# A change to a kernel

A Trainium2 kernel in raw Bass. Each change is traced through the code before it is run; then its result is given, and at the end why.

## The inputs

From the reference program:

~~~python
kernel_name = 'mk_cond_resid_d4_seqx_r4_aca9e0'
~~~

The reference program's inputs, by name, type and shape:

~~~text
x: float32 [64, 64, 512]
itok_B_1_198: int32 [64]
itok_B_0_7: int32 [64]
fside_8xS_0: float32 [8, 64]
L0_cond_weights: float32 [200, 64, 64]
L1_cond_weights: float32 [8, 64, 64]
L2_cond_weights: float32 [8, 64, 64]
L3_cond_Wg: float32 [512, 2048]
L3_cond_Wu: float32 [512, 2048]
L3_cond_Wd: float32 [2048, 512]
L3_cond_Ag: float32 [8, 512, 16]
L3_cond_Bg: float32 [8, 16, 2048]
L3_cond_Au: float32 [8, 512, 16]
L3_cond_Bu: float32 [8, 16, 2048]
L3_cond_Ad: float32 [8, 2048, 16]
L3_cond_Bd: float32 [8, 16, 512]
~~~

## The kernel

This version passes the check below. Parts that the changes do not touch are left out, as marked.

~~~python
from contextlib import ExitStack
import concourse.bass as bass
from concourse import mybir
F32 = mybir.dt.float32
F32R = mybir.dt.float32r
I32 = mybir.dt.int32
U32 = mybir.dt.uint32
ALU = mybir.AluOpType
ACT = mybir.ActivationFunctionType
P = 128
SAMPLES, C, T = 64, 64, 512
ADAPTERS, RANK = 8, 16
HIDDEN = 2048
KC = T // P
BLOCKS = HIDDEN // P
PAIRS = SAMPLES // 2
QUARTERS = 4
QP = PAIRS // QUARTERS
TP = QP // 2
TOK = TP * P
SUPER = BLOCKS // 2
UNITS = BLOCKS + 1
A11, S1, A12, S2, A22_T3, S3, A22 = range(7)
S4 = A22_T3
KH = 2 * TOK
WH = 2 * P
DOWN_COLS = T + P
# ... lines 28 to 30 left out
TURNS_FROM = 5
WARM_UP = (10, 14, 10)
SUBJECTS = 200
# ... lines 34 to 40 stand in the diff
    with ExitStack() as ctx:
        def sb(name, shape, dt=F32):
            return ctx.enter_context(nc.sbuf_tensor(name, shape, dt))
        def bank(name):
            return ctx.enter_context(nc.psum_tensor(name, [P, 512], F32))
        def sem(name):
            return ctx.enter_context(nc.semaphore(name))
        xo_hi = sb("xo_hi", [P, 7, KH], F32R)
        xo_lo = sb("xo_lo", [P, 7, KH], F32R)
        acc = sb("acc", [P, 2, QP, T])
        u = sb("u", [P, 2, 2 * TOK], F32R)
        vacc = sb("vacc", [P, 2, TOK])
# ... lines 53 to 55 left out
        wd_raw = sb("wd_raw", [P, 2, DOWN_COLS])
# ... lines 57 to 59 left out
        g0 = sb("g0", [P, TOK])
        g1 = sb("g1", [P, TOK])
        up0 = sb("up0", [P, TOK])
        up1 = sb("up1", [P, TOK])
# ... lines 64 to 66 left out
        st_lo = sb("st_lo", [P, 7, WH])
        st_a21 = sb("st_a21", [P, WH])
# ... lines 69 to 75 left out
        pattern = sb("pattern", [P, 2, 4 * RANK])
        sel = sb("sel", [P, TP, 2, 2, 4 * RANK], F32R)
        ints = sb("ints", [P, 2, SAMPLES], I32)
        adf = sb("adf", [P, SAMPLES])
        pair_ad = sb("pair_ad", [P, PAIRS])
# ... lines 81 to 88 stand in the diff
        r_int = sb("r_int", [P, RANK], I32)
        r_int2 = sb("r_int2", [P, RANK], I32)
        idx_w = sb("idx_w", [P, PAIRS, 2], I32)
        idx_b = sb("idx_b", [P, PAIRS], I32)
        table = sb("table", [P, 8])
        px = bank("px")
        py = bank("py")
        pz = bank("pz")
        pd = [bank(f"pd{i}") for i in range(4)]
        pv = bank("pv")
        def four(ap):
            return ap.rearrange("p (j n) -> p j n", j=TP)
# ... lines 101 to 104 left out
        ea_four = [four(acc[:, 1, t, :]) for t in range(2)]
        eb_four = [four(acc[:, 1, 2 + t, :]) for t in range(2)]
        f_four = [four(acc[:, 1, 4 + t, :]) for t in range(2)]
# ... lines 108 to 116 stand in the diff
        layer_banks = pd + [px, py, pv, pz]
        turn_banks = [py, pv, py, pv]
        ints_in = sem("ints_in")
        bias_in = sem("bias_in")
        e0_in = sem("e0_in")
# ... lines 122 to 124 left out
        e_out = sem("e_out")
        oe_in = [sem(f"oe_in{i}") for i in range(2)]
# ... lines 127 to 131 left out
        bias_done = sem("bias_done")
        b_hi_done = sem("b_hi_done")
        b_lo_done = sem("b_lo_done")
# ... lines 135 to 146 stand in the diff
        o_a1_done = sem("o_a1_done")
        o_a2_kept = sem("o_a2_kept")
        o_s1_sum = sem("o_s1_sum")
        o_s2_sum = sem("o_s2_sum")
        o_s3_sum = sem("o_s3_sum")
        o_s4_sum = sem("o_s4_sum")
        o_hi = [sem(f"o_hi{k}") for k in range(7)]
        o_done = [sem(f"o_done{k}") for k in range(7)]
# ... lines 155 to 174 left out
        w_done = [sem(f"w_done{g}") for g in range(4)]
# ... lines 176 to 187 left out
        s1_kept = sem("s1_kept")
# ... lines 189 to 201 left out
        down_add = sem("down_add")
        ua_hi_done = sem("ua_hi_done")
        ua_done = sem("ua_done")
        sel_done = sem("sel_done")
        sel_mm = sem("sel_mm")
# ... lines 207 to 267 left out
        def _(sp):
            def load_x(q, t):
                src = x[16 * q + 8 * t:16 * q + 8 * t + 8].rearrange("(q s) c t -> (s c) q t", s=2)
                sp.dma_start(acc[:, q % 2, TP * t:TP * (t + 1), :], src).then_inc(x_in[q % 2][t], 16)
            def load_weights(n):
# ... lines 273 to 278 stand in the diff
                sp.dma_start(wd_raw[:, n % 2, :], w_dn[n % BLOCKS]).then_inc(dn_in[n % 2], 16)
            def load_b(k):
                slots, cols = piece(k)
                for before in range(k):
                    if set(range(7)[piece(before)[0]]) & set(range(7)[slots]):
                        sp.wait_ge(b_out[before], piece_out(before))
                sp.dma_start(st_lo[:, slots, :].rearrange("p g n -> p (g n)"), b_rows[:, cols]
                             ).then_inc(b_in[k], 16)
# ... lines 287 to 300 left out
            def store_last_pairs():
                q = QUARTERS - 1
                for p in range(TP, QP):
                    first = 2 * (QP * q + p)
                    sp.wait_ge(y_add, q * QP + p + 1)
                    sp.dma_start(out[first:first + 2].rearrange("s c t -> (s c) t"), acc[:, q % 2, p, :]
                                 ).then_inc(y_out[q % 2][1], 16)
            def store_y(q, t):
                first = 16 * q + 8 * t
# ... lines 310 to 329 stand in the diff
            store_b(0)
            load_b(1)
            sp.wait_ge(o_done[S4], 1)
            load_down(0)
            load_down(1)
            for q, b in units():
# ... lines 336 to 357 left out
                if (q, b) == (0, BDN_AT - 1):
                    for half in range(2):
                        sp.wait_ge(xops_out[half], TP * 64)
                    sp.dma_start(st_lo[:, 0:2, :].rearrange("p k n -> p (k n)"), bd_rows).then_inc(bdn_in, 16)
# ... lines 362 to 364 left out
                if b == BLOCKS - 1 and q + 1 < QUARTERS:
                    for half in range(2):
# ... lines 367 to 381 stand in the diff
                for half in range(2):
                    sp.wait_ge(y_out[half][t], (1 + TP if t and half == (QUARTERS - 1) % 2 else 2) * 16)
            for k in range(PIECES):
                sp.wait_ge(b_out[k], piece_out(k))
            sp.wait_ge(e_out, 2 * 16)
        @block.gpsimd
        def _(gp):
            chain = [0]
            def link(ins):
                chain[0] += 1
                ins.then_inc(pool_step, 1)
                gp.wait_ge(pool_step, chain[0])
            def gather_rows(dst, rows_of, rows, semaphore):
                gp.indirect_dma_start(out=dst, out_offset=None, in_=rows_of,
                                      in_offset=bass.IndirectOffsetOnAxis(ap=rows.bitcast(U32), axis=0)
                                      ).then_inc(semaphore, 16)
# ... lines 398 to 408 left out
            def low(dst, src_raw, src_hi):
                return gp.tensor_tensor(dst, src_raw, src_hi, ALU.subtract)
            gp.iota(p_int[:, 0:1], [[0, 1]], base=0, channel_multiplier=1).then_inc(consts, 1)
            gp.iota(r_int[:, :], [[1, RANK]], base=P, channel_multiplier=-1).then_inc(consts, 1)
            link(gp.memset(ident[:, :], 0.0))
            gp.affine_select(out=ident[:, :], in_=ident[:, :], compare_op=ALU.not_equal, fill=1.0, base=0,
                             pattern=[[-1, P]], channel_multiplier=1).then_inc(consts, 1)
            gp.wait_ge(idx_done, 1)
# ... lines 417 to 433 stand in the diff
                low(part(st_lo[:, slots, :]), st_lo[:, slots, :], part(st_hi[:, slots, :])).then_inc(b_lo_done, 1)
            def down_low(n):
                gp.wait_ge(dn_hi_done, n + 1)
                low(wd_lo[:, n % 2, :], wd_raw[:, n % 2, :], wd_hi[:, n % 2, :]).then_inc(dn_done, 1)
            def h_low(q, b, t):
                gp.wait_ge(h_hi_done[t], blocks_done(q, b))
                low(h_lo[:, t, b % 2, :], (g1 if t else g0)[:, :], h_hi[:, t, b % 2, :]).then_inc(h_lo_done[t], 1)
# ... lines 441 to 475 left out
        def _(act):
            def copy(dst, src):
                return act.activation(dst, src, ACT.Copy)
            def weights_high(n, g):
                lo, hi = GROUPS[g]
                act.wait_ge(t_done, 4 * n + (1, 3, 2, 4)[g])
                src = w_raw[:, :, g, :] if g < 3 else w_raw[:, 1:2, 3, :]
                copy(wg_hi[:, lo:hi, :], src).then_inc(w_hi_done[g], 1)
            def down_high(n):
                act.wait_ge(dn_in[n % 2], (n // 2 + 1) * 16)
                copy(wd_hi[:, n % 2, :], wd_raw[:, n % 2, :]).then_inc(dn_hi_done, 1)
            def b_high(k):
                slots, _ = piece(k)
                act.wait_ge(b_in[k], 16)
                copy(part(st_hi[:, slots, :]), st_lo[:, slots, :]).then_inc(b_hi_done, 1)
            def add_bias(dst, psum, pair):
# ... lines 492 to 522 stand in the diff
                    act.wait_ge(bdown_mm, q * QP + TP * t)
                copy(v_parts(q, t)[0], vacc[:, t, :]).then_inc(v_hi_done, 1)
            def ua_high(q, t, m):
                src = ((g0, up0), (g1, up1))[t][m]
                if q:
                    act.wait_ge(down_mm, 5 * (phase(q - 1, SUPER - 1, t) + 1))
# ... lines 529 to 537 left out
            for q, b in units():
                n = unit(q, b)
                last = n + 1 == QUARTERS * UNITS
# ... lines 541 to 558 left out
                copy(g0[:, :], px[:, :]).then_inc(s1_kept, 1)
                act.wait_ge(p5_mm, n + 1)
                if b == 0:
                    act.wait_ge(ua_done, 4 * q + 4)
# ... lines 563 to 574 stand in the diff
                    if turns(q, j) > 1:
                        for half in range(2):
# ... lines 577 to 648 left out
        def _(dve):
            chain = [0]
            def link(ins):
                chain[0] += 1
                ins.then_inc(dve_step, 1)
                dve.wait_ge(dve_step, chain[0])
            def gather_numbers():
# ... lines 656 to 660 left out
                for s in range(2):
                    rows = slice(s * C, (s + 1) * C)
# ... lines 663 to 666 left out
                dve.tensor_scalar(idx_w[:, :, 0], pair_su[:, :], float(C), p_f[:, 5:6], ALU.mult, ALU.add)
                dve.tensor_scalar(idx_w[:, :, 1], pair_ad[:, :], float(C), p_f[:, 6:7], ALU.mult, ALU.add
                                  ).then_inc(idx_done, 1)
            def block_numbers():
# ... lines 671 to 695 stand in the diff
                    for term in (part, part + 2):
                        dve.tensor_scalar(pattern[:, part, term * RANK:(term + 1) * RANK], r_int2[:, :],
                                          0.0, None, ALU.is_equal)
                link(dve.tensor_scalar(onehot[:, :], adf[:, :], p_f[:, 0:1], None, ALU.is_equal))
            def sums(n):
                raw_w, to = (lambda g: w_raw[:, 0, g, :]), (lambda g: w_raw[:, 1, g, :])
                dve.wait_ge(raw_in, (n + 1) * 16)
                dve.tensor_tensor(to(0), raw_w(3), raw_w(0), ALU.subtract).then_inc(t_done, 1)
                dve.tensor_tensor(to(2), raw_w(2), raw_w(3), ALU.subtract).then_inc(t_done, 1)
                dve.wait_ge(t_done, 4 * n + 1)
                dve.tensor_tensor(to(1), raw_w(2), to(0), ALU.subtract).then_inc(t_done, 1)
                dve.wait_ge(t_done, 4 * n + 3)
                dve.tensor_tensor(to(3), raw_w(1), to(1), ALU.subtract).then_inc(t_done, 1)
            def weights_low(n, g):
                lo, hi = GROUPS[g]
                src = w_raw[:, :, g, :] if g < 3 else w_raw[:, 1:2, 3, :]
                dve.wait_ge(w_hi_done[g], n + 1)
                dve.tensor_tensor(wg_lo[:, lo:hi, :], src, wg_hi[:, lo:hi, :], ALU.subtract).then_inc(w_done[g], 1)
            def b_low(k):
                slots, _ = piece(k)
# ... lines 716 to 732 stand in the diff
            dve.tensor_scalar(p_int[:, 2:3], p0, 63, None, ALU.bitwise_and)
            link(dve.tensor_scalar(p_int[:, 5:6], p0, 6, None, ALU.logical_shift_right))
# ... lines 735 to 757 stand in the diff
                    xo_lo[:, A11:A12 + 1:2, :].rearrange("p k (c n) -> p k c n", c=2)[:, :, :, j * P:(j + 1) * P],
                    pd[j][:, :].rearrange("p (k c n) -> p k c n", k=2, c=2),
# ... lines 760 to 799 stand in the diff
                dve.wait_ge(turn_kept, g)
                dve.tensor_tensor(a(S1), st_a21[:, :], a(A22), ALU.add).then_inc(s1_summed, 1)
                dve.tensor_tensor(a(S3), a(A11), st_a21[:, :], ALU.subtract)
                dve.wait_ge(s1_summed, g)
                dve.tensor_tensor(a(S2), a(S1), a(A11), ALU.subtract).then_inc(s2_summed, 1)
                dve.wait_ge(s2_summed, g)
                dve.tensor_tensor(a(S4), a(A12), a(S2), ALU.subtract).then_inc(turn_summed, 1)
# ... lines 807 to 810 left out
            def add_down(q, m, t):
                d = phase(q, m, t)
                for r, j in enumerate(order(d)):
                    dve.wait_ge(down_mm, 5 * d + r + 1)
                    if j == 4:
                        if m == 0:
                            ins = dve.tensor_copy(vacc[:, t, :], pv[:, :])
                        else:
                            ins = dve.tensor_tensor(vacc[:, t, :], pv[:, :], vacc[:, t, :], ALU.add)
                    else:
                        dst = acc[:, q % 2, TP * t + j, :]
                        ins = dve.tensor_tensor(dst, pd[j][:, :], dst, ALU.add)
# ... lines 823 to 825 left out
            def v_mask(q, t):
                first = 2 * (q * QP + TP * t)
                dve.wait_ge(down_add, added(phase(q, SUPER - 1, t), 4))
                v3 = vacc[:, t, :].rearrange("p (s c) -> p s c", c=C)
                dve.tensor_tensor(
                    v3, v3, onehot[:, first:first + 2 * TP].unsqueeze(2).to_broadcast([P, 2 * TP, C]),
                    ALU.mult).then_inc(v_masked, 1)
            def v_low(q, t):
# ... lines 834 to 841 stand in the diff
            def ua_low(q, t, m, nth):
# ... lines 843 to 858 stand in the diff
                    dve.tensor_tensor(
                        u[:, m, t * TOK:(t + 1) * TOK].rearrange("p (j s c) -> p j s c", j=TP, s=2),
# ... lines 861 to 871 stand in the diff
                if b == -1 and q:
# ... lines 873 to 879 stand in the diff
                    e = made(q, i)
                    dve.wait_ge(e_mm, e)
                    if e > 1:
                        dve.wait_ge(layer_mm, e - 1)
# ... lines 884 to 890 stand in the diff
                    token_low(q, parts_at(q, b))
                dve.wait_ge(p7_mm, n + 1)
                dve.wait_ge(s5_kept, n + 1)
                dve.tensor_tensor(up1[:, :], px[:, :], up1[:, :], ALU.add).then_inc(u3_done, 1)
# ... lines 895 to 900 left out
                if b >= 0:
# ... lines 902 to 906 left out
                    dve.tensor_tensor(up1[:, :], pz[:, :], up1[:, :], ALU.add).then_inc(c22_done, 1)
# ... lines 908 to 911 left out
                    dve.tensor_tensor(g1[:, :], g1[:, :], up1[:, :], ALU.mult).then_inc(h_done[1], 1)
                    if not last:
# ... lines 914 to 926 stand in the diff
                    if last:
                        v_low(q, phase_at[2])
                if b == BLOCKS - 1 and q + 1 < QUARTERS:
# ... lines 930 to 935 left out
        def _(pe):
# ... lines 937 to 955 left out
            def warm_up(count):
                for _ in range(count):
                    pe.matmul(px[:, 0:P], ident[:, :], ident[:, :], start=True, stop=True)
            def turn(par, t, j, psum):
                for c in range(KC):
                    ins = pe.transpose(psum[:, c * P:(c + 1) * P], acc[:, par, TP * t + j, c * P:(c + 1) * P],
                                       ident[:, :])
                return ins
# ... lines 964 to 996 left out
            def select(q, t):
                pe.wait_ge(ua_done, 4 * q + 2 * (t + 1))
                for j in range(TP):
                    pe.wait_ge(sel_done, q * QP + TP * t + j + 1)
                    for m, psum in enumerate(((py, pz), (pd[0], pd[1]))[t]):
                        for part, ua in enumerate((h_hi, h_lo)):
                            ins = pe.matmul(psum[:, j * P:(j + 1) * P],
                                            sel[:, j, part].rearrange("p s e -> p (s e)"),
                                            ua[:, t, m, j * P:(j + 1) * P], start=(part == 0), stop=(part == 1))
                    ins.then_inc(sel_mm, 1)
            def finish(q, t):
                pe.wait_ge(v_done, 2 * q + t + 1)
                vs = v_parts(q, t)
                for j in range(TP):
                    cols = slice(j * P, (j + 1) * P)
                    if t and q + 1 < QUARTERS:
                        pe.wait_ge(y_add, q * QP + j + 1)
                    elif t:
                        pe.wait_ge(down_add, added(phase(q, SUPER - 1, 1), j))
                    elif q + 1 == QUARTERS and j == TP - 1:
                        pe.wait_ge(y_add, q * QP + 1)
                    for i, (vp, w) in enumerate(((vs[0], bdn_hi), (vs[0], bdn_lo), (vs[1], bdn_hi))):
                        ins = pe.matmul(finish_bank(q, t, j)[:, :], vp[:, cols], w[:, :], start=(i == 0), stop=(i == 2))
                    ins.then_inc(bdown_mm, 1)
            pe.wait_ge(consts, 3)
            warm_up(WARM_UP[0])
            pe.wait_ge(e0_in, 2 * 16)
            pe.wait_ge(e2_done, 1)
# ... lines 1025 to 1062 stand in the diff
            for q, b in units():
                n = unit(q, b)
                i = pair_at(q, b)
                j = turn_at(q, b)
                adapters = b == -1
                first = n == 0
                pe.wait_ge(w_done[0], n + 1)
# ... lines 1070 to 1083 stand in the diff
                    pe.wait_ge(u_done, 4 * q + 1)
                elif n:
                    pe.wait_ge(c12_done, n)
                else:
                    pe.wait_ge(o_a2_kept, TP)
# ... lines 1089 to 1132 left out
                if b == 0:
                    if q:
                        pe.wait_ge(y_add, (q - 1) * QP + TP)
                    select(q, 1)
                pe.wait_ge(s5_kept, n + 1)
                if adapters:
                    tokens_ready(q, S4)
                ins = product(py, S4, False, True)
# ... lines 1141 to 1149 stand in the diff
                    pe.wait_ge(u_done, 4 * q + 4)
                    lora(pz, b, 1, 1, start=True).then_inc(lora22_mm, 1)
                pe.wait_ge(w_done[3], n + 1)
                pe.wait_ge(u3_done, n + 1)
                if adapters:
                    tokens_ready(q, A22)
                ins = product(px, A22, False, True)
                if not adapters:
# ... lines 1158 to 1163 stand in the diff
                if b == 0 and q:
                    pe.wait_ge(u_done, 4 * q + 4)
                    finish(q - 1, 1)
# ... lines 1167 to 1174 left out
def kernel(x, itok_B_1_198, itok_B_0_7, fside_8xS_0, L0_cond_weights, L1_cond_weights, L2_cond_weights,
# ... lines 1176 to 1180 left out
    def a(v):
        return np.asarray(v)
# ... lines 1183 to 1191 left out
    def adapters_out(w):
        return a(w).reshape(P, BLOCKS, 1, P)
    def in_half(w, s):
        rows = np.zeros((w.shape[0], C, 2, C), w.dtype)
# ... lines 1196 to 1211 stand in the diff
            [a(L3_cond_Wd).reshape(BLOCKS, P, T),
             a(L3_cond_Ad).reshape(ADAPTERS, BLOCKS, P, RANK).transpose(1, 2, 0, 3).reshape(BLOCKS, P, P)], axis=2),
        "b_rows": np.concatenate([adapters_out(L3_cond_Bg), adapters_out(L3_cond_Bu)], axis=2).reshape(P, -1),
        "bd_rows": a(L3_cond_Bd).reshape(P, T),
    }
    arrays = {name: np.ascontiguousarray(v) for name, v in arrays.items()}
    nc = bacc.Bacc("TRN2", target_bir_lowering=False, num_devices=1)
    t = {name: nc.dram_tensor(name, v.shape, mybir.dt.from_np(v.dtype), kind="ExternalInput").ap()
# ... lines 1220 to 1225 stand in the diff
~~~

## The check

Each version is built for the chip and then run in the instruction-level simulator with its race detector on. The run must end, and the outputs must be finite and agree with the reference within bounds. A version can fail by a data race, a semaphore race, a deadlock, NaN or inf, wrong values, a read of memory that it has not written, or a refusal by the build. The simulator fills memory that was never written with NaN and refuses most reads of bytes that still belong to an earlier tile. The race detector takes semaphore waits and drains, with what follows from them, as order. Queue order serves between TensorE's matmuls and transposes, except in the row-tile case below; on another engine it does not order a compute instruction's write after an earlier compute instruction's read, whatever the distance. It also counts as data races, when nothing orders them, two engines on one PSUM bank and 32-partition quadrant, reads included; two matmuls from different row tiles of one tiling mode into one bank and quadrant; and two Pool instructions in which different Q7 cores both read or both write the same 16 partitions, the cores being counted from each operand's start partition. A wait on an engine's compute instruction covers its earlier compute instructions. Most reads of SBUF or PSUM bytes last written under another tensor's name are refused, padding included.

## Change 1, to the kernel above

~~~diff
--- before.py
+++ after.py
@@ -34,7 +34,7 @@
 BW = 4 * P
 PIECES = SUPER - 1
 BDN_AT = 14
-def cond_resid_kernel(nc, x, subject, adapter, w0_rows, w1_pairs, w2_rows, bias_t, w_gu, w_dn, b_rows, bd_rows, out):
+def cond_resid_kernel(nc, x, subject, adapter, w0_rows, w1_pairs, w2_rows, bias_pairs, w_gu, w_dn, b_rows, bd_rows, out):
     b_table = [nc.dram_tensor(f"b_table{m}", (2 * P, BW), F32).ap() for m in range(SUPER)]
     e_table = nc.dram_tensor("e_table", (2 * ADAPTERS * C, P), F32).ap()
     xops = nc.dram_tensor("xops", (2, 7, P, KH), F32).ap()
@@ -81,8 +81,6 @@
         pair_su = sb("pair_su", [P, PAIRS])
         onehot = sb("onehot", [P, SAMPLES])
         bias = sb("bias", [P, PAIRS])
-        bias_n = sb("bias_n", [P, PAIRS])
-        bias_src = sb("bias_src", [P, ADAPTERS])
         p_int = sb("p_int", [P, 8], I32)
         p_f = sb("p_f", [P, 8])
         half_mask = sb("half_mask", [P, 2])
@@ -108,9 +106,16 @@
         w1_four = four(acc[:, 1, 6, :])
         w2_four = four(acc[:, 1, 7, 0:TP * C])
         e2_four = four(acc[:, 1, 7, TP * C:2 * TP * C])
-        es_four = vacc[:, :, :].rearrange("p a n -> p (a n)")[:, 0:3 * TP * C].rearrange("p (j n) -> p j n", j=TP)
-        eye_two = up1[:, 0:C]
-        a2_raw = [acc[:, 1, i, :] for i in (0, 1, 6, 7)]
+        vacc_all = vacc[:, :, :].rearrange("p a n -> p (a n)")
+        es_four = four(vacc_all[:, 0:3 * TP * C])
+        bias_src = vacc_all[:, 3 * TP * C:3 * TP * C + P]
+        eye_two = st_a21[:, 0:C]
+        eq_first = four(st_a21[:, C:2 * C])
+        eq_row = st_a21[:, 2 * C:2 * C + PAIRS]
+        pick = [a[:, :].rearrange("p (j n) -> p j n", j=TP) for a in (g0, g1, up0, up1)] \
+            + [four(wd_raw[:, i, 0:T]) for i in range(2)] \
+            + [four(st_lo[:, 4:6, :].rearrange("p k n -> p (k n)")), four(g0[:, :])]
+        a2_raw = [acc[:, 1, i:i + 2, :].rearrange("p a n -> p (a n)") for i in (0, 6)]
         s_raw = {S1: acc[:, 1, 2:4, :].rearrange("p a n -> p (a n)"), S2: acc[:, 1, 4:6, :].rearrange("p a n -> p (a n)"),
                  S3: vacc[:, :, :].rearrange("p a n -> p (a n)"),
                  S4: wd_raw[:, :, :].rearrange("p a n -> p (a n)")[:, 0:KH]}
@@ -135,12 +140,16 @@
         bdn_hi_done = sem("bdn_hi_done")
         bdn_done = sem("bdn_done")
         e2_done = sem("e2_done")
+        eq_done = sem("eq_done")
+        bias_mm = sem("bias_mm")
+        pick_made = sem("pick_made")
+        pick_mm = sem("pick_mm")
+        eb_done = sem("eb_done")
         oe_mm = sem("oe_mm")
         oe_add = sem("oe_add")
         of_mm = sem("of_mm")
         of_add = sem("of_add")
         o_layer_mm = sem("o_layer_mm")
-        o_layer_v = sem("o_layer_v")
         o_layer_a = sem("o_layer_a")
         o_turn = sem("o_turn")
         o_a1_hi = sem("o_a1_hi")
@@ -273,6 +282,10 @@
                 b = n % UNITS - 1
                 sp.dma_start(w_raw[:, 0, :, :].rearrange("p g n -> p (g n)"), w_gu[b if b >= 0 else BLOCKS]
                              ).then_inc(raw_in, 16)
+            def next_weights(n):
+                for g in range(4):
+                    sp.wait_ge(w_done[g], n + 2)
+                load_weights(n + 2)
             def load_down(n):
                 if n >= 2:
                     sp.wait_ge(dn_done, n - 1)
@@ -310,20 +323,19 @@
                 sp.wait_ge(y_add, q * QP + TP * (t + 1))
                 sp.dma_start(out[first:first + 8].rearrange("(q s) c t -> (s c) q t", s=2),
                              acc[:, q % 2, TP * t:TP * (t + 1), :]).then_inc(y_out[q % 2][t], 16)
-            sp.dma_start(w1_four, w1_pairs.rearrange("j p n -> p j n")).then_inc(e0_in, 16)
-            sp.dma_start(w2_four, w2_rows.rearrange("(j p) n -> p j n", p=P)).then_inc(e0_in, 16)
             sp.dma_start(ints[:, 0, :], subject.partition_broadcast(P)).then_inc(ints_in, 16)
             sp.dma_start(ints[:, 1, :], adapter.partition_broadcast(P)).then_inc(ints_in, 16)
+            sp.dma_start(w2_four, w2_rows.rearrange("p (j n) -> p j n", j=TP)).then_inc(e0_in, 16)
+            sp.dma_start(w1_four, w1_pairs.rearrange("p (j n) -> p j n", j=TP)).then_inc(e0_in, 16)
+            sp.dma_start(bias_src, bias_pairs).then_inc(bias_in, 16)
             load_x(0, 0)
             load_weights(0)
-            for s in range(2):
-                sp.dma_start(bias_src[s * C:(s + 1) * C, :], bias_t).then_inc(bias_in, 16)
+            load_x(0, 1)
+            load_b(0)
             sp.wait_ge(oe_add, 1)
             for s in range(2):
                 sp.dma_start(e_table[s * ADAPTERS * C:(s + 1) * ADAPTERS * C].rearrange("(j p) n -> p j n", p=P),
                              es_four[:, :, (1 - s) * C:(1 - s) * C + P]).then_inc(e_out, 16)
-            load_x(0, 1)
-            load_b(0)
             for g in range(4):
                 sp.wait_ge(w_done[g], 1)
             load_weights(1)
@@ -367,15 +379,15 @@
                         sp.wait_ge(xops_out[half], TP * (q + 1) * 64)
                     for done, k in ((p1_mm, A11), (p5_mm, S1), (p6_mm, S2), (p2_mm, A12), (p7_mm, S3), (p3_mm, S4),
                                     (p4_mm, A22)):
+                        if k == A22:
+                            next_weights(n)
                         sp.wait_ge(done, n + 1)
                         for g, xo in enumerate((xo_hi, xo_lo)):
                             sp.dma_start(raw(xo[:, k, :]), xops[g, k]).then_inc(xop_in[k], 16)
                     load_down(blocks_done(q, b))
                     load_down(blocks_done(q, b) + 1)
-                if n + 2 < QUARTERS * UNITS:
-                    for g in range(4):
-                        sp.wait_ge(w_done[g], n + 2)
-                    load_weights(n + 2)
+                elif n + 2 < QUARTERS * UNITS:
+                    next_weights(n)
             store_y(QUARTERS - 1, 0)
             store_last_pairs()
             for t in range(2):
@@ -417,17 +429,11 @@
             for t in range(2):
                 for j in range(TP):
                     gather_rows(ea_four[t][:, j, :], w0_rows, idx_w[:, TP * t + j, 0:1], oe_in[t])
-                if t == 0:
-                    gp.wait_ge(e_out, 2 * 16)
-                for j in range(TP):
-                    gather_rows(eb_four[t][:, j, :], e_table, idx_w[:, TP * t + j, 1:2], oe_in[t])
-            for k in (S2, S4):
-                gp.wait_ge(o_hi[k], 1)
-                low(xo_lo[:, k, :], s_raw[k], xo_hi[:, k, :]).then_inc(o_done[k], 1)
             gp.wait_ge(idx_b_done, 1)
             gp.wait_ge(b_out[0], piece_out(0))
             for t in range(2):
                 gather_b(0, 0, t)
+            gp.wait_ge(e_out, 2 * 16)
             def b_low(k):
                 slots, _ = piece(k)
                 gp.wait_ge(b_hi_done, k + 1)
@@ -492,31 +498,28 @@
                 return act.activation(dst, psum, ACT.Identity, bias=bias[:, pair:pair + 1])
             act.wait_ge(consts, 3)
             act.activation(table[:, :], ident[:, 0:8], ACT.Silu)
+            act.wait_ge(bias_mm, 1)
+            copy(bias[:, :], py[:, 0:PAIRS]).then_inc(bias_done, 1)
             for g in (0, 2, 1, 3):
                 weights_high(0, g)
+            b_high(0)
             act.wait_ge(bias_done, 1)
-            for p in (1, 3):
-                act.wait_ge(o_layer_mm, p + 1)
-                add_bias(acc[:, 0, p, :], layer_banks[p][:, :], p).then_inc(o_layer_a, 1)
-            for j in range(TP):
-                act.wait_ge(o_turn, j + 1)
-                copy(xo_hi[:, A11:A12 + 1:2, :].rearrange("p k (c n) -> p k c n", c=2)[:, :, :, j * P:(j + 1) * P],
-                     pd[j][:, :].rearrange("p (k c n) -> p k c n", k=2, c=2)).then_inc(o_a1_hi, 1)
-            b_high(0)
-            for p in (5, 7):
-                act.wait_ge(o_layer_mm, p + 1)
-                add_bias(acc[:, 0, p, :], layer_banks[p][:, :], p).then_inc(o_layer_a, 1)
-            for j in range(TP):
-                act.wait_ge(o_turn, TP + j + 1)
-                copy(a2_raw[j], turn_banks[j][:, :]).then_inc(o_a2_kept, 1)
+            for t in range(2):
+                for p in range(TP * t, TP * (t + 1)):
+                    act.wait_ge(o_layer_mm, p + 1)
+                    add_bias(acc[:, 0, p, :], layer_banks[p][:, :], p).then_inc(o_layer_a, 1)
+                for j in range(TP):
+                    act.wait_ge(o_turn, TP * t + j + 1)
+                    if t == 0:
+                        copy(xo_hi[:, A11:A12 + 1:2, :].rearrange("p k (c n) -> p k c n", c=2)[:, :, :, j * P:(j + 1) * P],
+                             pd[j][:, :].rearrange("p (k c n) -> p k c n", k=2, c=2)).then_inc(o_a1_hi, 1)
+                    else:
+                        copy(acc[:, 1, :, j * P:(j + 1) * P].rearrange("p (k c) n -> p k c n", c=2)[:, 0:4:3],
+                             turn_banks[j][:, :].rearrange("p (k c n) -> p k c n", k=2, c=2)).then_inc(o_a2_kept, 1)
             for k, summed in ((S1, o_s1_sum), (S2, o_s2_sum), (S3, o_s3_sum), (S4, o_s4_sum)):
-                act.wait_ge(summed, TP)
+                act.wait_ge(summed, 2 if k == S1 else TP)
                 copy(xo_hi[:, k, :], s_raw[k]).then_inc(o_hi[k], 1)
-            act.wait_ge(o_a2_kept, TP)
-            for j in range(TP):
-                ins = copy(xo_hi[:, A22, :].rearrange("p (c n) -> p c n", c=2)[:, :, j * P:(j + 1) * P],
-                           a2_raw[j][:, WH:2 * WH].rearrange("p (c n) -> p c n", c=2))
-            ins.then_inc(o_hi[A22], 1)
+            copy(xo_hi[:, A22, :], a2_raw[1]).then_inc(o_hi[A22], 1)
             def v_high(q, t):
                 act.wait_ge(v_masked, 2 * q + t + 1)
                 if q + 1 < QUARTERS:
@@ -563,12 +566,14 @@
                 elif n:
                     act.wait_ge(h_done[1], blocks_done(q, b - 1))
                 copy(up1[:, :], py[:, :]).then_inc(s5_kept, 1)
-                if not last:
+                if not last and b > 0:
                     weights_high(n + 1, 0)
                 act.wait_ge(p6_mm, n + 1)
                 if b != 0 and n:
                     act.wait_ge(h_done[0], blocks_done(q, b - 1))
                 copy(up0[:, :], px[:, :]).then_inc(s2_kept, 1)
+                if not last and b <= 0:
+                    weights_high(n + 1, 0)
                 j = turn_at(q, b)
                 if j is not None:
                     act.wait_ge(turn_mm, turns(q, j))
@@ -671,25 +676,23 @@
                 dve.tensor_scalar(p_int[:, 1:2], p0, 4, None, ALU.logical_shift_right)
                 dve.tensor_scalar(p_int[:, 3:4], p0, 5, 1, ALU.logical_shift_right, ALU.bitwise_and)
                 dve.tensor_scalar(r_int2[:, :], r_int[:, :], 15, None, ALU.bitwise_and)
-                dve.tensor_copy(adf[:, :], ints[:, 1, :])
                 link(dve.tensor_scalar(p_int[:, 4:5], p0, 15, None, ALU.bitwise_and))
                 dve.tensor_copy(p_f[:, 0:1], p_int[:, 1:2])
                 link(dve.tensor_scalar(p_f[:, 2:3], p_int[:, 3:4], float(P), None, ALU.mult))
                 link(dve.tensor_tensor(p_f[:, 3:4], p_f[:, 2:3], p_int[:, 4:5], ALU.add))
                 dve.tensor_scalar(idx_b[:, :], pair_ad[:, :], float(RANK), p_f[:, 3:4], ALU.mult, ALU.add
                                   ).then_inc(idx_b_done, 1)
-            def bias_table():
-                dve.wait_ge(bias_in, 2 * 16)
-                for a in range(ADAPTERS):
-                    ins = dve.tensor_scalar((bias_n if a else bias)[:, :], pair_ad[:, :], float(a),
-                                            bias_src[:, a:a + 1], ALU.is_equal, ALU.mult)
-                    link(ins)
-                    if a:
-                        ins = dve.tensor_tensor(bias[:, :], bias[:, :], bias_n[:, :], ALU.add)
-                        if a + 1 < ADAPTERS:
-                            link(ins)
-                ins.then_inc(bias_done, 1)
-                dve.wait_ge(bias_done, 1)
+            def picks(p):
+                dve.tensor_tensor(
+                    pick[p].rearrange("p j (s c) -> p j s c", s=2),
+                    eq_first[:, :, 2 * p:2 * p + 2].unsqueeze(3).to_broadcast([P, TP, 2, C]),
+                    eye_two.unsqueeze(1).unsqueeze(1).to_broadcast([P, TP, 2, C]), ALU.mult).then_inc(pick_made, 1)
+            def picked(t):
+                dve.wait_ge(pick_mm, t + 1)
+                dve.tensor_tensor(
+                    eb_four[t].rearrange("p j (s d) -> p j s d", s=2),
+                    four((pz, px)[t][:, 0:TP * C]).unsqueeze(2).to_broadcast([P, TP, 2, C]),
+                    half_mask[:, :].unsqueeze(1).unsqueeze(3).to_broadcast([P, TP, 2, C]), ALU.mult).then_inc(eb_done, 1)
             def tables():
                 link(dve.memset(pattern[:, :, :], 0.0))
                 for part in range(2):
@@ -716,17 +719,26 @@
                 dve.wait_ge(b_hi_done, k + 1)
                 dve.tensor_tensor(part(st_lo[:, slots, :]), st_lo[:, slots, :], part(st_hi[:, slots, :]), ALU.subtract
                                   ).then_inc(b_lo_done, 1)
-            def o_layer(p):
-                dve.wait_ge(o_layer_mm, p + 1)
-                dve.tensor_scalar(acc[:, 0, p, :], layer_banks[p][:, :], bias[:, p:p + 1], None, ALU.add
-                                  ).then_inc(o_layer_v, 1)
             def o_combine(t):
                 dve.wait_ge(of_mm, t + 1)
-                dve.tensor_tensor(f_four[t], four((pv, pz)[t][:, :]), eb_four[t], ALU.add).then_inc(of_add, 1)
-            def of_pair(k, j):
-                return s_raw[k].rearrange("p (c n) -> p c n", c=2)[:, :, j * P:(j + 1) * P]
+                dve.tensor_tensor(f_four[t], four((pv, py)[t][:, :]), eb_four[t], ALU.add).then_inc(of_add, 1)
+            def of_pair(ap, j):
+                return ap.rearrange("p (c n) -> p c n", c=2)[:, :, j * P:(j + 1) * P]
+            def o_low(k, src):
+                dve.wait_ge(o_hi[k], 1)
+                dve.tensor_tensor(xo_lo[:, k, :], src, xo_hi[:, k, :], ALU.subtract).then_inc(o_done[k], 1)
             def chunks(ap):
                 return ap.rearrange("p (c n) -> p c n", c=2)
+            def selectors(q, t):
+                for j in range(TP):
+                    p = q * QP + TP * t + j
+                    if p >= TP:
+                        dve.wait_ge(sel_mm, p - TP + 1)
+                    dve.tensor_tensor(
+                        sel[:, j],
+                        pattern[:, :, :].unsqueeze(2).to_broadcast([P, 2, 2, 4 * RANK]),
+                        onehot[:, 2 * p:2 * p + 2].unsqueeze(1).unsqueeze(3).to_broadcast([P, 2, 2, 4 * RANK]),
+                        ALU.mult).then_inc(sel_done, 1)
             dve.memset(es_four, 0.0)
             dve.wait_ge(consts, 2)
             p0 = p_int[:, 0:1]
@@ -735,23 +747,38 @@
             link(dve.tensor_copy(half_mask[:, 1:2], p_int[:, 5:6]))
             link(dve.tensor_scalar(half_mask[:, 0:1], half_mask[:, 1:2], -1.0, 1.0, ALU.mult, ALU.add))
             gather_numbers()
+            dve.tensor_copy(adf[:, :], ints[:, 1, :])
             dve.wait_ge(consts, 3)
             link(dve.tensor_tensor(eye_two, ident[:, 0:C], ident[:, C:2 * C], ALU.add))
             dve.wait_ge(e0_in, 2 * 16)
             dve.tensor_tensor(e2_four, w2_four, eye_two.unsqueeze(1).to_broadcast([P, TP, C]), ALU.add
                               ).then_inc(e2_done, 1)
+            dve.tensor_scalar(eq_row, pair_ad[:, :], p_f[:, 1:2], None, ALU.is_equal).then_inc(eq_done, 1)
+            for j in range(TP):
+                ins = dve.tensor_scalar(eq_first[:, j, :], adf[:, 0:2 * QP], p_f[:, 4:5], float(2 * j),
+                                        ALU.subtract, ALU.is_equal)
+            link(ins)
+            for p in range(TP):
+                picks(p)
             dve.wait_ge(e2_done, 1)
             dve.wait_ge(oe_mm, 1)
             dve.tensor_tensor(es_four[:, :, C:2 * C], four(pv[:, 0:TP * C]), e2_four, ALU.add).then_inc(oe_add, 1)
+            for p in range(TP, QP - 1):
+                picks(p)
+            picked(0)
+            picks(QP - 1)
+            sums(0)
+            dve.wait_ge(eb_done, 1)
+            o_combine(0)
+            picked(1)
             block_numbers()
-            sums(0)
-            bias_table()
             for g in (0, 2, 1, 3):
                 weights_low(0, g)
+            dve.wait_ge(eb_done, 2)
+            o_combine(1)
+            b_low(0)
             tables()
-            o_combine(0)
-            for p in (0, 2):
-                o_layer(p)
+            selectors(0, 0)
             for j in range(TP):
                 dve.wait_ge(o_a1_hi, j + 1)
                 ins = dve.tensor_tensor(
@@ -760,40 +787,26 @@
                     xo_hi[:, A11:A12 + 1:2, :].rearrange("p k (c n) -> p k c n", c=2)[:, :, :, j * P:(j + 1) * P],
                     ALU.subtract)
             ins.then_inc(o_a1_done, 1)
-            b_low(0)
-            o_combine(1)
-            for p in (4, 6):
-                o_layer(p)
+            for i in range(2):
+                both = [a.rearrange("p (c n) -> p c n", c=2)[:, :, 2 * i * P:2 * (i + 1) * P] for a in (s_raw[S1], *a2_raw)]
+                dve.wait_ge(o_a2_kept, 2 * (i + 1))
+                dve.tensor_tensor(both[0], both[1], both[2], ALU.add).then_inc(o_s1_sum, 1)
+            dve.wait_ge(o_s1_sum, 2)
             for j in range(TP):
-                dve.wait_ge(o_a2_kept, j + 1)
-                dve.tensor_tensor(of_pair(S1, j), chunks(a2_raw[j][:, 0:WH]), chunks(a2_raw[j][:, WH:2 * WH]), ALU.add
-                                  ).then_inc(o_s1_sum, 1)
+                dve.tensor_tensor(of_pair(s_raw[S2], j), of_pair(s_raw[S1], j), chunks(pd[j][:, 0:WH]), ALU.subtract
+                                  ).then_inc(o_s2_sum, 1)
+            o_low(S1, s_raw[S1])
             for j in range(TP):
-                dve.wait_ge(o_s1_sum, j + 1)
-                dve.tensor_tensor(of_pair(S2, j), of_pair(S1, j), chunks(pd[j][:, 0:WH]), ALU.subtract
-                                  ).then_inc(o_s2_sum, 1)
+                dve.tensor_tensor(of_pair(s_raw[S3], j), chunks(pd[j][:, 0:WH]), of_pair(a2_raw[0], j), ALU.subtract
+                                  ).then_inc(o_s3_sum, 1)
+            o_low(S2, s_raw[S2])
             dve.wait_ge(o_s2_sum, TP)
             for j in range(TP):
-                dve.tensor_tensor(of_pair(S4, j), chunks(pd[j][:, WH:2 * WH]), of_pair(S2, j), ALU.subtract
+                dve.tensor_tensor(of_pair(s_raw[S4], j), chunks(pd[j][:, WH:2 * WH]), of_pair(s_raw[S2], j), ALU.subtract
                                   ).then_inc(o_s4_sum, 1)
-            for k in (S1,):
-                dve.wait_ge(o_hi[k], 1)
-                dve.tensor_tensor(xo_lo[:, k, :], s_raw[k], xo_hi[:, k, :], ALU.subtract
-                                  ).then_inc(o_done[k], 1)
-            for j in range(TP):
-                dve.tensor_tensor(of_pair(S3, j), chunks(pd[j][:, 0:WH]), chunks(a2_raw[j][:, 0:WH]), ALU.subtract
-                                  ).then_inc(o_s3_sum, 1)
-            dve.wait_ge(o_s3_sum, TP)
-            dve.wait_ge(o_hi[S3], 1)
-            dve.tensor_tensor(xo_lo[:, S3, :], s_raw[S3], xo_hi[:, S3, :], ALU.subtract
-                              ).then_inc(o_done[S3], 1)
-            dve.wait_ge(o_hi[A22], 1)
-            for j in range(TP):
-                ins = dve.tensor_tensor(xo_lo[:, A22, :].rearrange("p (c n) -> p c n", c=2)[:, :, j * P:(j + 1) * P],
-                                        chunks(a2_raw[j][:, WH:2 * WH]),
-                                        xo_hi[:, A22, :].rearrange("p (c n) -> p c n", c=2)[:, :, j * P:(j + 1) * P],
-                                        ALU.subtract)
-            ins.then_inc(o_done[A22], 1)
+            o_low(S3, s_raw[S3])
+            o_low(S4, s_raw[S4])
+            o_low(A22, a2_raw[1])
             def token_sums(q, j):
                 a = lambda k: st_lo[:, k, :]
                 g = turns(q, j)
@@ -834,8 +847,8 @@
                 dve.wait_ge(v_hi_done, 2 * q + t + 1)
                 hi, lo = v_parts(q, t)
                 dve.tensor_tensor(lo, vacc[:, t, :], hi, ALU.subtract).then_inc(v_done, 1)
-            def finish(q, t):
-                for j in range(TP):
+            def finish(q, t, pairs=range(TP)):
+                for j in pairs:
                     dve.wait_ge(bdown_mm, q * QP + TP * t + j + 1)
                     dst = acc[:, q % 2, TP * t + j, :]
                     dve.tensor_tensor(dst, finish_bank(q, t, j)[:, :], dst, ALU.add).then_inc(y_add, 1)
@@ -843,16 +856,6 @@
                 src = ((g0, up0), (g1, up1))[t][m]
                 dve.wait_ge(ua_hi_done, 4 * q + nth)
                 dve.tensor_tensor(h_lo[:, t, m, :], src[:, :], h_hi[:, t, m, :], ALU.subtract).then_inc(ua_done, 1)
-            def selectors(q, t):
-                for j in range(TP):
-                    p = q * QP + TP * t + j
-                    if p >= TP:
-                        dve.wait_ge(sel_mm, p - TP + 1)
-                    dve.tensor_tensor(
-                        sel[:, j],
-                        pattern[:, :, :].unsqueeze(2).to_broadcast([P, 2, 2, 4 * RANK]),
-                        onehot[:, 2 * p:2 * p + 2].unsqueeze(1).unsqueeze(3).to_broadcast([P, 2, 2, 4 * RANK]),
-                        ALU.mult).then_inc(sel_done, 1)
             def select(q, t):
                 dve.wait_ge(sel_mm, q * QP + TP * (t + 1))
                 for m, psum in enumerate(((py, pz), (pd[0], pd[1]))[t]):
@@ -861,11 +864,10 @@
                         psum[:, :].rearrange("p (j s c) -> p j s c", j=TP, s=2),
                         half_mask[:, :].unsqueeze(1).unsqueeze(3).to_broadcast([P, TP, 2, C]),
                         ALU.mult).then_inc(u_done, 1)
-            selectors(0, 0)
             for q, b in units():
                 n = unit(q, b)
                 last = n + 1 == QUARTERS * UNITS
-                if not last:
+                if not last and b > 0:
                     sums(n + 1)
                 if parts_at(q, b) is not None:
                     token_sums(q, parts_at(q, b))
@@ -873,7 +875,7 @@
                     v_low(q - 1, 0)
                 if b == 0 and q:
                     v_low(q - 1, 1)
-                if not last:
+                if not last and b > 0:
                     weights_low(n + 1, 0)
                 i = pair_at(q, b)
                 if i is not None:
@@ -884,7 +886,11 @@
                     dve.tensor_tensor(f_one[:, :], pd[2][:, 0:P], eb_one[:, i % 2, :], ALU.add
                                       ).then_inc(f_done, 1)
                 dve.wait_ge(p2_mm, n + 1)
+                dve.wait_ge(s1_kept, n + 1)
                 dve.tensor_tensor(g0[:, :], pz[:, :], g0[:, :], ALU.add).then_inc(c11_done, 1)
+                if not last and b <= 0:
+                    sums(n + 1)
+                    weights_low(n + 1, 0)
                 if not last:
                     weights_low(n + 1, 1)
                 if parts_at(q, b) is not None:
@@ -914,13 +920,15 @@
                         weights_low(n + 1, 3)
                 else:
                     ua_low(q, 0, 1, 2)
-                    if q:
-                        finish(q - 1, 0)
                     ua_low(q, 1, 1, 3)
-                    select(q, 0)
-                    ua_low(q, 1, 0, 4)
                     weights_low(n + 1, 2)
                     weights_low(n + 1, 3)
+                    ua_low(q, 1, 0, 4)
+                    if q:
+                        finish(q - 1, 0, range(0, 2))
+                    select(q, 0)
+                    if q:
+                        finish(q - 1, 0, range(2, TP))
                     selectors(q, 1)
                 for phase_at in down_phases(q, b):
                     add_down(*phase_at)
@@ -1025,38 +1033,43 @@
             for j in range(TP):
                 ins = pe.matmul(pv[:, j * C:(j + 1) * C], w1_four[:, j, :], e2_four[:, j, :], start=True, stop=True)
             ins.then_inc(oe_mm, 1)
-            for t in range(2):
-                warm_up(WARM_UP[1 + t])
-                pe.wait_ge(oe_in[t], 2 * TP * 16)
-                if t == 0:
-                    pe.wait_ge(oe_add, 1)
+            pe.wait_ge(bias_in, 16)
+            pe.wait_ge(eq_done, 1)
+            pe.matmul(py[:, 0:PAIRS], bias_src, eq_row, start=True, stop=True).then_inc(bias_mm, 1)
+            warm_up(WARM_UP[1])
+            pe.wait_ge(oe_add, 1)
+            for p in range(QP):
+                pe.wait_ge(pick_made, p + 1)
                 for j in range(TP):
-                    ins = pe.matmul((pv, pz)[t][:, j * P:(j + 1) * P], ea_four[t][:, j, :], eb_four[t][:, j, :],
+                    ins = pe.matmul((pz, px)[p // TP][:, p % TP * C:(p % TP + 1) * C], pick[p][:, j, :], es_four[:, j, C:2 * C],
+                                    start=(j == 0), stop=(j == TP - 1))
+                if p % TP == TP - 1:
+                    ins.then_inc(pick_mm, 1)
+            def o_combine(t):
+                pe.wait_ge(oe_in[t], TP * 16)
+                pe.wait_ge(eb_done, t + 1)
+                for j in range(TP):
+                    ins = pe.matmul((pv, py)[t][:, j * P:(j + 1) * P], ea_four[t][:, j, :], eb_four[t][:, j, :],
                                     start=True, stop=True)
                 ins.then_inc(of_mm, 1)
+            def o_layers(t):
                 pe.wait_ge(x_in[0][t], 16)
                 pe.wait_ge(of_add, t + 1)
                 for j in range(TP):
                     p = TP * t + j
                     pe.matmul(layer_banks[p][:, :], f_four[t][:, j, :], acc[:, 0, p, :], start=True, stop=True
                               ).then_inc(o_layer_mm, 1)
-                if t == 0:
-                    for j in range(TP):
-                        if j % 2:
-                            pe.wait_ge(o_layer_a, j // 2 + 1)
-                        else:
-                            pe.wait_ge(o_layer_v, j // 2 + 1)
-                        turn(0, 0, j, pd[j]).then_inc(o_turn, 1)
+            pe.wait_ge(bias_done, 1)
+            o_combine(0)
+            o_layers(0)
+            o_combine(1)
+            for j in range(TP):
+                pe.wait_ge(o_layer_a, j + 1)
+                turn(0, 0, j, pd[j]).then_inc(o_turn, 1)
+            pe.wait_ge(eb_done, 2)
+            o_layers(1)
             def first_turn(j):
-                p = TP + j
-                if p % 2:
-                    pe.wait_ge(o_layer_a, p // 2 + 1)
-                else:
-                    pe.wait_ge(o_layer_v, p // 2 + 1)
-                if j == 0:
-                    pe.wait_ge(o_layer_a, 3)
-                if j == 1:
-                    pe.wait_ge(o_layer_v, 4)
+                pe.wait_ge(o_layer_a, (6, 7, 7, 8)[j])
                 if j >= 2:
                     pe.wait_ge(o_a2_kept, j - 1)
                 turn(0, 1, j, turn_banks[j]).then_inc(o_turn, 1)
@@ -1070,14 +1083,14 @@
                 if n:
                     pe.wait_ge(c21_kept, n)
                 else:
-                    pe.wait_ge(o_layer_v, 3)
+                    pe.wait_ge(o_layer_a, TP + 1)
                 if adapters:
                     tokens_ready(q, A11)
                 product(px, A11, True, True).then_inc(p1_mm, 1)
                 if first:
                     for a in range(TP):
                         first_turn(a)
-                    pe.wait_ge(o_layer_a, 4)
+                    pe.wait_ge(o_layer_a, QP)
                     pe.wait_ge(w_done[1], 1)
                     product(pz, A12, True, True).then_inc(p2_mm, 1)
                 if b == 0:
@@ -1141,9 +1154,6 @@
                 if not adapters:
                     ins = lora(py, b, 1, 0)
                 ins.then_inc(p3_mm, 1)
-                if adapters and q:
-                    pe.wait_ge(down_add, 5 * q * 2 * SUPER)
-                    finish(q - 1, 0)
                 if not adapters:
                     pe.wait_ge(c11_done, n + 1)
                     pe.wait_ge(b_got_in[1], (q * SUPER + b // 2 + 1) * TP * 16)
@@ -1158,6 +1168,9 @@
                     ins = lora(px, b, 0, 1)
                 ins.then_inc(p4_mm, 1)
                 if adapters:
+                    if q:
+                        pe.wait_ge(down_add, 5 * q * 2 * SUPER)
+                        finish(q - 1, 0)
                     pe.wait_ge(c11_done, n + 1)
                     pe.wait_ge(c12_done, n + 1)
                     select(q, 0)
@@ -1196,16 +1209,21 @@
         rows[:, :, s, :] = w.transpose(0, 2, 1)
         return rows.reshape(-1, P)
     def in_pairs(w):
-        return np.stack([in_half(w, 0).reshape(-1, C, P)[0::2], in_half(w, 1).reshape(-1, C, P)[1::2]],
-                        axis=1).reshape(-1, P, P)
+        both = np.stack([in_half(w, 0).reshape(-1, C, P)[0::2], in_half(w, 1).reshape(-1, C, P)[1::2]], axis=1)
+        return both.reshape(-1, P, P).transpose(1, 0, 2).reshape(P, -1)
+    def by_adapter(w):
+        rows = np.zeros((2, C, 2, C), w.dtype)
+        for s in range(2):
+            rows[s, :ADAPTERS, s, :] = w
+        return rows.reshape(P, P)
     arrays = {
         "x": a(x),
         "subject": a(itok_B_1_198),
         "adapter": a(itok_B_0_7),
         "w0_rows": np.concatenate([in_half(a(L0_cond_weights), s) for s in range(2)], axis=0),
         "w1_pairs": in_pairs(a(L1_cond_weights)),
-        "w2_rows": a(L2_cond_weights).reshape(-1, C),
-        "bias_t": a(fside_8xS_0).T,
+        "w2_rows": a(L2_cond_weights).reshape(-1, P, C).transpose(1, 0, 2).reshape(P, -1),
+        "bias_pairs": by_adapter(a(fside_8xS_0)),
         "w_gu": np.concatenate([gate_up(by_block(L3_cond_Wg), by_block(L3_cond_Wu)),
                                 gate_up(adapters_in(L3_cond_Ag), adapters_in(L3_cond_Au))], axis=0),
         "w_dn": np.concatenate(
@@ -1220,6 +1238,6 @@
          for name, v in arrays.items()}
     out = nc.dram_tensor("out", (SAMPLES, C, T), F32, kind="ExternalOutput").ap()
     cond_resid_kernel(nc, t["x"], t["subject"], t["adapter"], t["w0_rows"], t["w1_pairs"], t["w2_rows"],
-                      t["bias_t"], t["w_gu"], t["w_dn"], t["b_rows"], t["bd_rows"], out)
+                      t["bias_pairs"], t["w_gu"], t["w_dn"], t["b_rows"], t["bd_rows"], out)
     r = run_bass_kernel_spmd(nc, [arrays], core_ids=[0])
     return r.results[0]["out"]
~~~

### Trace

1. Hunks in order.
- Signature and host: `bias_pairs` [128,128] replaces `bias_t`; `w1_pairs`, `w2_rows` become [P, -1].
- `bias_n` and `bias_src` tensors go. New views: `bias_src` in `vacc`, `eye_two`/`eq_first`/`eq_row` in `st_a21`, `pick[0..7]` in `g0,g1,up0,up1,wd_raw,st_lo,g0`; `a2_raw` becomes two row pairs of `acc[:,1]`.
- Semaphores: adds `eq_done,bias_mm,pick_made,pick_mm,eb_done`; drops `o_layer_v`.
- SP: `next_weights`; loads reordered; one `bias_in` DMA.
- Pool: the `eb_four` gathers and the S2/S4 lows go; the `e_out` wait moves.
- ACT: bias copied from `py`; all eight `add_bias`; strided `a2_raw` copy; `weights_high` moves for b<=0.
- DVE: `picks`, `picked`, prologue reorder, `o_low`, main-loop moves.
- PE: bias matmul, pick matmuls into `pz`/`px`, `o_combine` into `pv`/`py`, `finish` moves.

2. Shapes. TP=4, QP=8, TOK=512, WH=256.
- `vacc_all` has 1024 columns: `es_four` 0:768, `bias_src` 768:896. The memset and the bias DMA are disjoint.
- `st_a21` has 256 columns: `eye_two` 0:64, `eq_first` 64:128 (4×16, matching `adf[:, 0:16]`), `eq_row` 128:160.
- Each `pick` is [P,4,128]; `st_lo[:, 4:6]` gives 512 columns.
- The ACT slice `[:, 0:4:3]` takes k=0 and 3, rows 0,1 and 6,7, which are `a2_raw[0]` and `a2_raw[1]`.
- All operands are fp32 and each new DVE instruction has at most one PSUM input.

3. Index columns. `eq_row` reads `p_f[:, 1:2]` and `eq_first` reads `p_f[:, 4:5]`, both before `block_numbers()`. The printed code writes columns 0, 2, 3 only. Lines 656 to 666 are left out, so the writer of columns 1 and 4 cannot be checked. `adf` is copied after `gather_numbers()` and is followed by `link(eye_two)`, which covers it before `eq_first`.

4. Is `pick[7]`, the second use of `g0`, written while PE reads `pick[0]`? `picks(QP - 1)` follows `picked(0)`, which has `dve.wait_ge(pick_mm, 1)`. That increment sits on the last matmul of p=3. The Trainium skill, TensorE: Matmul & The Clock Gate, states that matmuls end in program order, so p=0 is done. Closed.

5. Does `pick[6]` = `st_lo[:, 4:6]` meet the B pieces? `load_b(0)` is now issued with no wait, and `b_low(0)` writes its slots; `load_b(1)` follows `store_b(0)`. `piece` is left out, so the slots are not known. Either overlap with a later piece is ordered through `b_low(0)`, which follows `picked(1)` and `pick_mm` 2. An overlap with piece 0 would not be, and this stays open.

6. Pick groups in PSUM. p=0..3 write `pz` columns 0,64,128,192, each group j=0..3 complete before the next `start`. The Trainium skill, PSUM — Partial Sum Buffer, says a start clears bits, not data, so finished groups survive. `px` also takes `warm_up(WARM_UP[1])` earlier on PE only.

7. Bank hand-overs in the prologue.
- `py`: bias matmul, then ACT after `bias_mm`, then `o_combine(1)` after `pe.wait_ge(bias_done, 1)`. DVE reads it after `of_mm` 2, and `o_layers(1)` p=5 waits `of_add` 2.
- `pv`: DVE read with `oe_add`; PE waits `oe_add` 1 before `o_combine(0)`. p=6 follows `of_add` 1.
- `pz`: read by `picked(0)`, rewritten at p=7 after `eb_done` 1. `px`: read by `picked(1)`, rewritten at p=4 after `eb_done` 2.
- `pd[j]`: ACT reads, `turn` waits `o_layer_a` j+1; ACT copies; DVE waits `o_a1_hi` j+1. Later DVE reads of `pd` follow `o_a1_hi` 4.
- `first_turn`: j=0 into `py` waits 6 (p=5 read), j=1 into `pv` waits 7 (p=6), j=2 needs row 6 (7) and `o_a2_kept` 1, j=3 waits 8 and `o_a2_kept` 2. `product(px)` waits 5.
Every pair has its wait.

8. `acc[:,1]` reuse.
- `eb_four` rows 2,3 are read by PE and by DVE, which waits `eb_done` 1 and 2 for its own writes.
- The `a2_raw` copies overwrite rows 0,1 (`ea_four`) and 6,7 (`w1,w2,e2`). PE reads precede the `o_turn` increment. The DVE read of `e2_four` is covered by `oe_add`, which PE waited.
- `s_raw[S1]` overwrites rows 2,3 after `o_a2_kept` 2, which follows `of_add` 2 through PE. `s_raw[S2]` overwrites `f_four` after `o_layers(1)` by the same chain.
- `o_s1_sum` now reaches 2; ACT waits 2 and DVE waits 2.
- The A22 copy has no `o_a2_kept` wait, but ACT waited `o_s1_sum` 2, whose instruction waited `o_a2_kept` 4.

9. `s_raw[S3]` is `vacc`, over `es_four` and `bias_src`. PE reads precede `o_turn`. The `e_table` DMAs also read `es_four`; the old order came from the Pool `e_out` wait through `oe_in`, which this change removes. SP order now: stores, `w_done` waits, `load_weights(1)`, `store_b(0)`. Does any chain from `e_out` reach DVE before `of_pair(s_raw[S3], j)`?
- Pool waits `e_out` 32 after `gather_b(0, 0, t)`. After raising `oe_add` and before the S3 writes DVE waits on `o_a2_kept`, `o_s1_sum`, `o_hi[S1]`, `o_a1_hi`, `b_hi_done` 1, `of_mm`, `w_hi_done`, `pick_mm`, `eb_done`, `raw_in`, `t_done` and its own `dve_step`.
- The only Pool signals upstream of these are `consts` and `oe_in`, both issued before the `e_out` wait. `b_low(0)` is on DVE, and `b_high(0)` waits `b_in[0]`, loaded before the stores.
- PE before `first_turn` waits `w_done[0]` 1, `o_layer_a`, and `tokens_ready(0, A11)`, whose body is left out; A11 is produced by ACT and DVE with `o_a1_done`.
- SP waits `e_out` only at the end of the kernel. The Trainium skill, DMA: Bandwidth & Descriptors, gives the completion semaphore as the only order a DMA offers, so later SP loads imply nothing.
No printed wait puts the DMA read of `vacc` columns 0:768 before the DVE write of the same columns. This is a write after read with nothing between.

10. `s_raw[S4]` over `wd_raw` (`pick[4]`, `pick[5]`) follows `pick_mm` 2 on DVE; `load_down(0)` still waits `o_done[S4]`, now raised by DVE after `o_hi[S4]`.

11. Deadlock in the prologue? PE needs `pick_made` 5..7, issued by DVE after `oe_mm`, and 8 after `pick_mm` 1. ACT needs `bias_mm` before `weights_high(0)`; DVE `weights_low(0)` precedes `o_combine(1)`, and ACT reaches `weights_high` and `b_high(0)` before any `o_layer_mm` wait. No cycle arises.

12. Main loop. For n=0, `sums(1)` follows `p2_mm` 1 and `s1_kept` 1 and waits `raw_in` 32, loaded after `w_done` 1. ACT issues `weights_high(n+1, 0)` after the `s2_kept` copy, which needs `p6_mm`; the PE waits before it are partly left out. The new `s1_kept` wait replaces the cover that `weights_low` gave. `next_weights(n)` before the `p4_mm` wait needs `w_done` n+2, which for b=15 does not rest on the later loads in printed code. PE `finish(q-1, 0)` still precedes `select(q, 0)`, matching the DVE order of pairs 0,1, select, pairs 2,3; `finish_bank` is left out.

13. Weighing. The bank and `acc` hand-overs close. Step 9 does not: the S3 subtraction into `vacc` lost its order after the `e_table` stores when the `e_out` wait moved behind the gathers. The missing order holds on every schedule and falls in the prologue, ahead of the open main-loop points. The forecast is a data race; the doubt is a left-out wait that could carry `e_out` to DVE.

Verdict before the run: it fails with a data race (chance of passing: 22 in 100).

### Result

The version failed with a data race.

~~~text
RaceCondition: Single-core race (core 0)
WRITE(vacc) without proper synchronization with prior op READ(vacc) that updates e_out to 16, but this WRITE only waited on e_out >= 0. The prior op is SDMA packets on HWDGE queue of SP (qSPDynamicHW) engines 0,1,2,3,4,5,6,7,8,9,10,11,12,13,14,15 (#9 on engine 0).
Prior Instruction I-62 :  SP DMACopy wait:S[oe_add]>=1 out=[dt.float32@e_table_set:[[128, 128], [16384, 4], [1, 128]]] in=[dt.float32@vacc_set+64:[[1024, 128], [192, 4], [1, 128]]] queue=qSPDynamicHW mode=Copy oob_is_err=True cce_op=AluOpType.bypass single_packet=False ant_dge_precooked=True  update:S[e_out]+=16
Current Instruction I-4917 : DVE TensorTensor out=[dt.float32@vacc_set:[[1024, 128], [512, 2], [1, 128]]] in=[dt.float32@pd0_set:[[512, 128], [1, 256]], dt.float32@acc_set+4096:[[8192, 128], [512, 2], [1, 128]]] op=AluOpType.subtract  update:S[o_s3_sum]++1
~~~

## Trying a fix

Step 9 found it: I-62 is an `e_table` store reading `es_four` in `vacc`, I-4917 the `o_s3_sum` subtraction, and "e_out >= 0" the missing order. DVE must wait for both stores, 32, before the first S3 write; waiting there leaves the gathers and stores early.

~~~diff
--- before.py
+++ after.py
@@ -797,4 +797,5 @@
                                   ).then_inc(o_s2_sum, 1)
             o_low(S1, s_raw[S1])
+            dve.wait_ge(e_out, 2 * 16)
             for j in range(TP):
                 dve.tensor_tensor(of_pair(s_raw[S3], j), chunks(pd[j][:, 0:WH]), of_pair(a2_raw[0], j), ALU.subtract
~~~

The wait for 32 counts every increment of `e_out`, so both reads of `vacc` end before DVE overwrites it. The stores need only `oe_add` 1, raised earlier on DVE, and the SP loads printed before them carry no wait in view, so no cycle arises. The added line has little risk; what remains is a second fault in the moved main-loop work, whose `finish_bank` and several waits are left out. Chance of passing: 77 in 100.

The patched version passed the check.

The run confirms that order after both `e_table` stores was what the check lacked, and that the prologue closes no cycle with it; the patched version was not run on a chip. The patch cures the fault. It gives up overlap of DVE work from the S3 loop on with an unfinished store. The same wait on PE before `o_layers(1)` should also serve (not run), carried by `o_turn` and `o_a2_kept`, but would hold PE earlier.

## Why change 1 failed

The deciding rule: an engine's write over a DMA's source must be ordered after the DMA's reads, and a wait for the full completion count gives that order. It rests on the page named in step 9, which calls the completion semaphore the ordering a kernel author has.

Before the change, PE's `oe_in[t]` wait at `2 * TP * 16` counted `eb_four` gathers that Pool issued after its `e_out` wait, and the order went on through `o_turn` and `o_a2_kept` to DVE.

A chip is exposed too: a late store would carry S3 values into `e_table`. Much work lies between the accesses, so the overlap may be rare; not run.

The trace in hindsight. Step 9 decided it, with the right cause. Three slips did not affect it. Step 2, "All operands are fp32": `ints` is I32 and `xo_hi`, `xo_lo` are F32R. Step 3, "Lines 656 to 666 are left out": the loop `for s in range(2):` with its `rows` slice inside that span is printed. Step 9, "the only order a DMA offers, so later SP loads imply nothing": within one ring a later packet's write comes after an earlier packet's read, but no printed wait upstream of the S3 write counts an SP load issued after the stores.

The message settles step 13's doubt: no left-out wait, `tokens_ready` included, carries `e_out` to DVE before the S3 write. Steps 3, 5 and 12 rested on left-out lines (`p_f` columns 1 and 4, `piece`, `finish_bank`). The patched version keeps all of these unchanged, so they raise no fault in the simulator. The trace named no second fault.

To carry over. When a change moves or removes a wait on a DMA's semaphore, or the work that carried that wait onward, find every later writer of that DMA's source buffer, under each view of it. Check that the writer is still ordered after the DMA's reads, for an engine normally by a chain of waits from the full completion count; a later packet's write on the same ring already follows the earlier read.
